# A change to a kernel

A Trainium2 kernel in Tile. Each change is traced through the code before it is run; then its result is given, and at the end why.

## The kernel

This version passes the check below. Parts that the changes do not touch are left out, as marked.

~~~python
from contextlib import ExitStack
import concourse.bass as bass
import concourse.tile as tile
from concourse import mybir
from concourse._compat import with_exitstack
F32 = mybir.dt.float32
I32 = mybir.dt.int32
AF = mybir.ActivationFunctionType
ALU = mybir.AluOpType
AX = mybir.AxisListType
P = 128
NEG = -9000000000000000.0
@with_exitstack
def gat_kernel(
    ctx: ExitStack,
    tc: tile.TileContext,
    xT,
    xn,
    xkvT,
    qT,
    adj,
    wsT,
# ... lines 23 to 33 left out
):
    nc = tc.nc
    B, F, N = xT.shape
    NG, L = adj.shape[3], adj.shape[4]
    H, DH = 16, 32
    C = F // P
    HL = P // DH
    NT = N // P
    BM = B * NG
    S = 2 * NG
    W = H * S
    ND = NG - 1
    WD = H * 2 * ND
    R = P // HL
    SCALE = float(1.0 / DH**0.5)
    PSUM = bass.MemoryType.PSUM
    DRAM = bass.MemoryType.DRAM
    const = ctx.enter_context(tc.tile_pool(name="const", bufs=1))
    dram = ctx.enter_context(tc.tile_pool(name="dram", bufs=1, space=DRAM))
    load = ctx.enter_context(tc.tile_pool(name="load", bufs=2))
    sfp = ctx.enter_context(tc.tile_pool(name="sfp", bufs=3))
    msk = ctx.enter_context(tc.tile_pool(name="msk", bufs=2))
    ps_s = ctx.enter_context(tc.tile_pool(name="ps_s", bufs=2, space=PSUM))
    ps_acc = ctx.enter_context(tc.tile_pool(name="ps_acc", bufs=4, space=PSUM))
    ctx.enter_context(tc.manual_schedule())
    ws_v = const.tile([P, C, F], F32, name="ws_v")
    qw = const.tile([P, C, B], F32, name="qw")
    bo = const.tile([P, C], F32, name="bo")
    wb_sb = const.tile([P, L], F32, name="wb_sb")
    bb_sb = const.tile([P, 1], F32, name="bb_sb")
    kvn = const.tile([P, C, BM], F32, name="kvn")
    g0 = const.tile([P, C, WD], F32, name="g0")
    zero = const.tile([P, HL * 2 * DH], F32, name="zero")
    cq_d = dram.tile([B, H, 2, NG], F32, name="cq_d")
    vw_d = dram.tile([2, C, BM, P], F32, name="vw_d")
    bd_d = dram.tile([C, B, 32, HL, 2, DH], F32, name="bd_d")
    g_d = dram.tile([C * C, P, B - 2, WD // C], F32, name="g_d")
    g1_d = dram.tile([C * C, P, WD // C], F32, name="g1_d")
    nz_d = dram.tile([B, N], F32, name="nz_d")
    xs, xns, rss, adjs, nzs, sfs, cqs, gs, vds = {}, {}, {}, {}, {}, {}, {}, {}, {}
    adds, fulls, wts, outs, held, sf_ps, conds, prods = {}, {}, {}, [], [None] * 3, {}, {}, {}
    def load_x(b):
        xs[b] = load.tile([P, C, N], F32, tag="x", name=f"x{b}", bufs=3)
        nc.sync.dma_start(xs[b], xT[b].rearrange("(c p) n -> p c n", p=P))
    def load_xn(b, h):
        t = xns[b, h] = load.tile([P, 2, F], F32, tag="xn", name=f"xn{b}_{h}")
        nc.sync.dma_start(t, xn[b].rearrange("(p j) f -> p j f", j=4)[:, 2 * h : 2 * h + 2])
    def load_adj(b, h):
        t = adjs[b, h] = load.tile([P, 2, S * L], I32, tag="adj", name=f"adj{b}_{h}", bufs=3)
        nc.sync.dma_start(
            t, adj[b, h * 2 * P : (h + 1) * 2 * P].rearrange("(t p) d m l -> p t (d m l)", p=P)
        )
    def load_cq(b):
        cqs[b] = load.tile([P, HL, S], F32, tag="cq", name=f"cq{b}")
        for a in range(HL):
            nc.sync.dma_start(
                cqs[b][bass.ts(a, R)].rearrange("p h m -> p (h m)"),
                cq_d[b : b + 1, bass.ts(a, HL)].rearrange("b h d m -> b (h d m)").partition_broadcast(R),
            )
    def load_keys(b):
        gs[b] = gp.tile([P, C, WD], F32, tag="g", name=f"g{b}")
        src = g1_d if b == 1 else g_d[:, :, b - 2]
        nc.sync.dma_start(gs[b].rearrange("p c (a w) -> p (c a) w", a=C), src.rearrange("x p w -> p x w"))
    def load_values(b):
        vds[b] = gp.tile([P, HL, 2, DH], F32, tag="vd", name=f"vd{b}", bufs=1)
        for c in range(C):
            nc.sync.dma_start(
                vds[b][bass.ts(c, 32)].rearrange("p e i g -> p (e i g)"), bd_d[c, b].rearrange("r e i g -> r (e i g)")
            )
    def clear_blocks(zero):
        nc.sync.dma_start(
            bd_d.rearrange("c b r e i g -> (c b r) (e i g)").rearrange("(n p) w -> p n w", p=P),
            zero.unsqueeze(1).to_broadcast([P, C * B * 32 // P, HL * 2 * DH]),
        )
    def blocks():
        bb = bd_d.rearrange("c b r e i g -> (c b) r e i g")
        vv = vw_d.rearrange("d c (b m) (e g) -> d (c b) m e g", m=NG, e=HL)
        for e in range(HL):
            for i in range(2):
                j = (e * S) // 32 + i
                for d in range(2):
                    lo = max(e * S + d * NG, 32 * j)
                    hi = min(e * S + (d + 1) * NG, 32 * j + 32)
                    if lo < hi:
                        m, r = lo - e * S - d * NG, lo - 32 * j
                        nc.sync.dma_start(bb[:, r : r + hi - lo, e, i], vv[d, :, m : m + hi - lo, e])
    def row_sum(b, j):
        if j == 0:
            rss[b] = msk.tile([P, 4], F32, tag="rs", name=f"rs{b}")
        t = xns[b, j // 2]
        nc.scalar.activation(t[:, j % 2], t[:, j % 2], AF.Identity, accum_out=rss[b][:, j : j + 1])
    def row_mask(b, queue=nc.sync):
        t = msk.tile([P, 4], F32, tag="nz4", name=f"nz4_{b}")
        nc.vector.tensor_scalar(t, rss[b], 0.0, None, ALU.not_equal)
        queue.dma_start(nz_d[b].rearrange("(p j) -> p j", j=4), t)
    def load_nz(b, queue=nc.sync):
        nzs[b] = load.tile([P, N], F32, tag="nz", name=f"nz{b}")
        queue.dma_start(nzs[b], nz_d[b : b + 1].partition_broadcast(P))
    def row_sums(b):
        t = rss[b] = load.tile([P, 2, F], F32, tag="xn", name=f"rx{b}")[:, 0]
        nc.gpsimd.tensor_add(t, xs[b][:, 0], xs[b][:, 1])
        for k in range(2, C):
            nc.gpsimd.tensor_add(t, t, xs[b][:, k])
    def row_flags(b):
        ps = ps_acc.tile([P, 512], F32, tag="acc", name=f"ps_nz{b}")
        nc.tensor.matmul(ps[:, :N], ones, rss[b], start=True, stop=True)
        nzs[b] = load.tile([P, N], F32, tag="nz", name=f"nz{b}")
        nc.vector.tensor_scalar(nzs[b], ps[:, :N], 0.0, None, ALU.not_equal)
    def self_feat(b, f, h, parts=((0, range(C)), (1, range(C)))):
        lo, hi = max(NG, h * N // 2), (h + 1) * N // 2
        for i, ks in parts:
            if (i, ks[0]) == (0, 0):
                if (f, h) == (0, 0):
                    sfs[b] = sfp.tile([P, C, N], F32, tag="sf", name=f"sf{b}")
                    nc.scalar.copy(sfs[b][:, :, :NG], kvn[:, :, bass.ts(b, NG)])
                held[0] = ps_acc.tile([P, 512], F32, tag="acc", name=f"ps_sf{b}_{f}{h}")
            for k in ks:
                for a in range(HL):
                    nc.tensor.matmul(
                        held[0][bass.ts(a, R), i * N // 2 : i * N // 2 + hi - lo],
                        ws_v[:, k, bass.ds((2 * f + i) * P + a * R, R)], xs[b][:, k, lo:hi],
                        start=(k == 0), stop=(k == C - 1),
                    )
            if (i, ks[-1]) == (1, C - 1):
                sf_ps[b, f, h] = held[0]
    def self_copy(b, f, h):
        lo, hi = max(NG, h * N // 2), (h + 1) * N // 2
        ps = sf_ps.pop((b, f, h))
        for i in range(2):
            nc.vector.scalar_tensor_tensor(
                sfs[b][:, 2 * f + i, lo:hi], nzs[b][:, lo:hi], qw[:, 2 * f + i, b : b + 1],
                ps[:, i * N // 2 : i * N // 2 + hi - lo], ALU.mult, ALU.add,
            )
    def mask_mul(b, h):
        a = adjs[b, h]
        p = prods[b, h] = msk.tile([P, 2 * S, L + 1], F32, tag="prod", name=f"prod{b}_{h}", bufs=1)
        nc.scalar.copy(p[:, :, :L], a.rearrange("p t (m l) -> p (t m) l", l=L))
        nc.gpsimd.tensor_mul(p[:, :, :L], p[:, :, :L], wb_sb.unsqueeze(1).to_broadcast([P, 2 * S, L]))
    def mask_count(b, h):
        a = adjs[b, h]
        cond = msk.tile([P, 2 * S], F32, tag="cond", name=f"cond{b}_{h}")
        nc.vector.tensor_reduce(cond, a.rearrange("p t (m l) -> p (t m) l", l=L), AX.X, ALU.add)
        nc.gpsimd.tensor_scalar(prods[b, h][:, :, L], cond, 0.0, NEG, ALU.is_le, ALU.mult)
    def mask_sum(b, h):
        add = conds[b, h] = msk.tile([P, 2 * S], F32, tag="add", name=f"add{b}_{h}")
        nc.vector.tensor_reduce(add, prods.pop((b, h)), AX.X, ALU.add)
        adds[b, h] = msk.tile([P, 2, HL, S], F32, tag="both", name=f"both{b}_{h}")
    def mask_spread(b, h, quarters=range(4)):
        add = conds[b, h]
        for a in quarters:
            for g in range(HL):
                r = bass.ts(g, R)
                nc.scalar.copy(adds[b, h][bass.ts(a, R), :, g], add[r].rearrange("p (t m) -> p t m", t=2))
    def mask_add(b, h):
        mask_sum(b, h)
        mask_spread(b, h)
    def full_add(b, nt):
        f = fulls[b, nt] = msk.tile([P, H * S], F32, tag="full", name=f"full{b}_{nt}").rearrange(
            "p (g h m) -> p g h m", g=HL, m=S
        )
        shape = [P, HL, HL, S]
        nc.gpsimd.tensor_add(
            f, cqs[b].unsqueeze(1).to_broadcast(shape),
            adds[b, nt // 2][:, nt % 2].unsqueeze(2).to_broadcast(shape),
        )
    def scores(b, nt, g, bank):
        keys = gs[b].rearrange("p c (a w) -> p c a w", a=HL)
        for j in range(2):
            for k in range(C):
                for a in range(HL):
                    nc.tensor.matmul(
                        bank[bass.ts(a, R), bass.ts(j, WD // HL)],
                        sfs[b][:, k, bass.ds(nt * P + (2 * g + j) * R, R)], keys[:, k, a],
                        start=(k == 0), stop=(k == C - 1),
                    )
    def softmax_view(f):
        return f.rearrange("p (a g) h (d m) -> p a (g h d) m", a=2, m=NG)
    full = [P, 2, H, NG]
    def weigh(b, nt, ps):
        f = softmax_view(fulls.pop((b, nt)))
        nc.vector.tensor_add(
            f[:, :, :, 1:], ps[:, :, : WD // 2].rearrange("p g (h m) -> p g h m", m=ND), f[:, :, :, 1:]
        )
        mx = ps[:, 0, WD // 2 : WD // 2 + 2 * H].rearrange("p (g h) -> p g h", g=2)
        nc.vector.tensor_reduce(mx, f, AX.X, ALU.max)
        s = soft.tile(full, F32, tag="s", name=f"s{b}_{nt}", bufs=3)
        nc.vector.tensor_sub(s, f, mx.unsqueeze(3).to_broadcast(full))
        return s
    def expo(s):
        sw = s.rearrange("p a h m -> p (a h m)")
        nc.scalar.activation(sw, sw, AF.Exp)
    def weigh_half(b, nt, bank, s, a):
        f = softmax_view(fulls[b, nt])[:, a]
        nc.vector.tensor_add(
            f[:, :, 1:], bank[:, : WD // 2].rearrange("p (h m) -> p h m", m=ND), f[:, :, 1:]
        )
        mx = bank[:, WD // 2 : WD // 2 + H]
        nc.vector.tensor_reduce(mx, f, AX.X, ALU.max)
        nc.vector.tensor_sub(s[:, a], f, mx.unsqueeze(2).to_broadcast([P, H, NG]))
        nc.scalar.activation(s[:, a], s[:, a], AF.Exp)
    def normal_half(b, nt, s, a, engine):
        sm = soft.tile([P, H], F32, tag="smh", name=f"sm{b}_{nt}{a}")
        nc.vector.tensor_reduce(sm, s[:, a], AX.X, ALU.add)
        nc.vector.reciprocal(sm, sm)
        engine.tensor_mul(s[:, a], s[:, a], sm.unsqueeze(2).to_broadcast([P, H, NG]))
    def turn_half(b, nt, s, a):
        nc.vector.transpose(
            wts[b][:, nt, bass.ts(a, W // 2)], s[:, a].rearrange("p h m -> p (h m)")
        )
    def normal(b, nt, s):
        sm = soft.tile([P, 2, H], F32, tag="sm", name=f"sm{b}_{nt}")
        nc.vector.tensor_reduce(sm, s, AX.X, ALU.add)
        nc.vector.reciprocal(sm, sm)
        nc.gpsimd.tensor_mul(s, s, sm.unsqueeze(3).to_broadcast(full))
    def turn(b, nt, s):
        if nt == 0:
            wts[b] = work.tile([P, NT, W], F32, tag="wt", name=f"wt{b}")
        nc.vector.transpose(wts[b][:, nt], s.rearrange("p a h m -> p (a h m)"))
    def attend(b, banks, tiles=slice(0, NT), start=True, stop=True):
        wt = wts[b][:, tiles].rearrange("p t (g w) -> p (t g) w", g=HL)
        for i in range(2):
            for e in range(HL):
                j = e * S // 32 + i
                for a in range(HL):
                    r = bass.ts(a, R)
                    nc.tensor.matmul(
                        banks[a][bass.ts(e, DH)].rearrange("p (t n) -> p t n", n=32),
                        vds[b][r, e, i], wt[r, :, bass.ts(j, 32)],
                        start=start and i == 0, stop=stop and i == 1,
                    )
    def finish(b, o, banks):
        for c in range(C):
            nc.vector.tensor_add(o[:, c], banks[c], sfs[b][:, c])
        for c in range(C):
            nc.scalar.activation(o[:, c], o[:, c], AF.Relu, bias=bo[:, c : c + 1])
    def residual(b, c, o):
        nc.gpsimd.tensor_add(o[:, c], o[:, c], xs[b][:, c])
        outs.append((b, c, o))
    def store():
        for b, c, o in outs:
            nc.sync.dma_start(out[b, bass.ts(c, P)], o[:, c])
        outs.clear()
    with tc.tile_pool(name="setup", bufs=1) as sp:
        wq_sb = sp.tile([P, 2, C, F], F32, name="wq_sb")
        wo_sb = sp.tile([P, 2, C, F], F32, name="wo_sb")
        khD = sp.tile([P, 2 * C, B * ND], F32, name="khD")
        kvT = sp.tile([P, C, BM], F32, name="kvT")
        q_sb = sp.tile([P, C, B], F32, name="q_sb")
        sel = sp.tile([P, B], F32, name="sel")
        bs_sb = sp.tile([P, C], F32, name="bs_sb")
        bk_sb = sp.tile([P, 2, C], F32, name="bk_sb")
        bq_sb = sp.tile([P, 2, C], F32, name="bq_sb")
        bo_sb = sp.tile([P, 2, C], F32, name="bo_sb")
        bqw = sp.tile([P, 2, C], F32, name="bqw")
        bqbd = sp.tile([P, 2, C, DH], F32, name="bqbd")
        ones = sp.tile([P, P], F32, name="ones")
        br_sb = sp.tile([P, F], F32, name="br_sb")
        ws_q = load.tile([P, C, F], F32, tag="x", name="ws_q", bufs=3)
        wk_sb = [sfp.tile([P, C, F], F32, tag="sf", name=f"wk{d}") for d in range(2)]
        with tc.tile_pool(name="setup_k", bufs=1) as sk:
            xkv = sk.tile([P, C, BM], F32, name="xkv")
            nzk = sk.tile([P, BM], F32, name="nzk")
            rsk = sk.tile([P, BM], F32, name="rsk")
            nc.vector.memset(ones, 1.0)
            ps_q = ps_s.tile([P, 2, 512], F32, tag="s", name="ps_q4")
            nc.vector.memset(ps_q[:, 0], 0.0)
            nc.vector.memset(bqbd, 0.0)
            nc.gpsimd.memset(zero, 0.0)
            nc.gpsimd.memset(sel, 0.0)
            for k in range(C):
                nc.gpsimd.affine_select(
                    out=sel, in_=sel, pattern=[[-1, B]], compare_op=ALU.not_equal, fill=1.0,
                    base=-k * DH, channel_multiplier=1,
                )
            warm = ps_acc.tile([P, 512], F32, tag="acc", name="ps_warm")
            for _ in range(7):
                nc.tensor.matmul(warm[:, :P], ones, ones, start=True, stop=True)
            def rows(sb, src, queue=nc.sync):
                queue.dma_start(sb, src.rearrange("(c p) f -> p c f", p=P))
            def kv_rows(k, queue=nc.sync):
                rows(xkv[:, k : k + 1], xkvT[bass.ts(k, P)])
                rows(ws_v[:, k : k + 1], wsT[bass.ts(k, P)], queue)
            kv_rows(0, nc.scalar)
            kv_rows(1, nc.scalar)
# ... lines 318 to 337 left out
            load_adj(0, 1)
            nc.gpsimd.tensor_add(rsk, xkv[:, 0], xkv[:, 1])
            for k in range(2, C):
                nc.gpsimd.tensor_add(rsk, rsk, xkv[:, k])
            kv_ps = [ps_acc.tile([P, 512], F32, tag="acc", name=f"ps_kv{fc}") for fc in range(C)]
            def kv_terms(fc, k):
                nc.tensor.matmul(
                    kv_ps[fc][:, :BM], ws_v[:, k, bass.ts(fc, P)], xkv[:, k],
                    start=(k == 0), stop=(k == C - 1),
                )
# ... lines 348 to 350 left out
            for k in range(C):
                nc.tensor.matmul(
                    ps_q[bass.ds(k * DH, B), 0], q_sb[:, k], ws_q[:, k], start=True, stop=True
                )
            q4 = sk.tile([P, F], F32, name="q4")
# ... lines 356 to 360 left out
            ps = ps_s.tile([P, 2, 512], F32, tag="s", name="ps_q")
# ... lines 362 to 372 left out
            for fc in range(C):
                qp = sk.tile([P, B, NG], F32, tag="qp", name=f"qp{fc}", bufs=4)
                engine = nc.gpsimd if fc else nc.vector
                engine.tensor_mul(
                    qp, nzk.rearrange("p (b m) -> p b m", m=NG),
                    qw[:, fc].unsqueeze(2).to_broadcast([P, B, NG]),
                )
                nc.vector.tensor_add(
                    kvn[:, fc], kv_ps[fc][:, :BM], qp.rearrange("p b m -> p (b m)")
                )
                nc.scalar.activation(kvT[:, fc], kvn[:, fc], AF.Identity, bias=bs_sb[:, fc : fc + 1])
            row_sums(0)
            def key_rows(d, jc):
                ps = ps_acc.tile([P, 512], F32, tag="acc", name=f"ps_k{d}{jc}")
                for k in range(C):
                    nc.tensor.matmul(
                        ps[:, :BM], wk_sb[d][:, k, bass.ts(jc, P)], kvT[:, k],
                        start=(k == 0), stop=(k == C - 1),
                    )
                p3 = ps[:, :BM].rearrange("p (b m) -> p b m", m=NG)
                kh0 = msk.tile([P, B], F32, tag="kh0", name=f"kh0{d}{jc}", bufs=4)
                nc.scalar.activation(kh0, p3[:, :, 0], AF.Identity, bias=bk_sb[:, d, jc : jc + 1])
                nc.vector.scalar_tensor_tensor(
                    khD[:, d * C + jc].rearrange("p (b m) -> p b m", m=ND), p3[:, :, 1:],
                    bk_sb[:, d, jc : jc + 1], kh0.unsqueeze(2).to_broadcast([P, B, ND]),
                    ALU.add, ALU.subtract,
                )
            def bias_terms(d, c):
                t = msk.tile([P, H * S], F32, tag="full", name=f"bqt{d}{c}")[:, :F]
                nc.vector.scalar_tensor_tensor(
                    t, wq_sb[:, d, c], 1.0, br_sb, ALU.mult, ALU.mult, accum_out=bqw[:, d, c : c + 1],
                )
            def biases():
                nc.vector.tensor_add(bqw, bqw, bq_sb)
                for hl in range(HL):
                    nc.vector.tensor_scalar(
                        bqbd[bass.ts(hl, DH), :, :, hl], bqw[bass.ts(hl, DH)], SCALE, None, ALU.mult
                    )
                nc.vector.tensor_add(bo, bo_sb[:, 0], bo_sb[:, 1])
                nc.vector.tensor_add(bo, bo, bs_sb)
        with tc.tile_pool(name="setup_g", bufs=4) as sg:
            def bias_scores(d):
                ps = ps_acc.tile([P, 512], F32, tag="acc", name=f"ps_c{d}")
                for c in range(C):
                    nc.tensor.matmul(
                        ps[bass.ts(c, DH), : B * ND], bqbd[:, d, c], khD[:, d * C + c],
                        start=True, stop=True,
                    )
                if d == 0:
                    stages["c"] = load.tile([P, 2, F], F32, tag="xn", name="c")
                    nc.gpsimd.memset(stages["c"][:, :, :BM], 0.0)
                t = stages["c"][:, d, :BM]
                nc.scalar.copy(
                    t.rearrange("p (b m) -> p b m", m=NG)[:, :, 1:],
                    ps[:, : B * ND].rearrange("p (b m) -> p b m", m=ND),
                )
                nc.gpsimd.tensor_add(t, t, bb_sb.to_broadcast([P, BM]))
                for c in range(C):
                    nc.gpsimd.dma_start(
                        cq_d[:, bass.ts(c, HL), d].rearrange("b h m -> h b m"),
                        t[c * DH : c * DH + HL].rearrange("p (b m) -> p b m", m=NG),
                    )
            def values(t, ds, k):
                rows = min(P, BM - t * P)
                if k == 0:
                    held[1 + t // 2] = ps_acc.tile([P, 512], F32, tag="acc", name=f"ps_v{t}{ds[0]}")
                ps = held[1 + t // 2]
                for i, d in enumerate(ds):
                    nc.tensor.matmul(
                        ps[bass.ds(i * rows, rows)], kvT[:, k, bass.ds(t * P, rows)], wo_sb[:, d, k],
                        start=(k == 0), stop=(k == C - 1),
                    )
                if k == C - 1:
                    v = msk.tile([P, H * S], F32, tag="full", name=f"v{t}{ds[0]}")[:, :F]
                    nc.vector.tensor_copy(v, ps)
                    for i, d in enumerate(ds):
                        nc.gpsimd.dma_start(
                            vw_d[d, :, bass.ds(t * P, rows)].rearrange("c r w -> r c w"),
                            v[bass.ds(i * rows, rows)].rearrange("p (c w) -> p c w", c=C),
                        )
            stages = {}
            HB = B // 2
            def keys(runs):
                pairs = [ps_s.tile([P, 2, 512], F32, tag="s", name=f"ps_g{runs[0]}{i}") for i in range(2)]
# ... lines 457 to 467 left out
                for fc, hg, d, lo, hi in runs:
                    n = (hi - lo) * HB * ND
                    if (fc, hg) not in stages:
                        stages[fc, hg] = sg.tile([P, B, HL, 2, ND], F32, tag="st", name=f"st{fc}{hg}")
# ... lines 472 to 488 left out
            def self_step(b, f, h, i, k):
                self_feat(b, f, h, ((i, (k,)),))
                if (i, k) == (1, C - 1):
                    self_copy(b, f, h)
# ... lines 493 to 516 left out
            for n, runs in enumerate(bursts):
# ... lines 518 to 525 left out
                first = n if first is None else first
                for kind in plan[n - first] if n - first < len(plan) else ():
                    f, args = steps[kind].pop(0)
                    f(*args)
                if n == 7:
                    mask_mul(0, 0)
                if n == 8:
                    mask_count(0, 0)
                if n == 10:
                    mask_sum(0, 0)
                    load_cq(0)
                if n == 11:
                    row_sums(1)
                if 10 < n < 15:
                    mask_spread(0, 0, (n - 11,))
                if n == 15:
                    mask_mul(0, 1)
                if n == 16:
                    mask_count(0, 1)
                if n == 18:
                    full_add(0, 0)
    soft = ctx.enter_context(tc.tile_pool(name="soft", bufs=2))
    gp = ctx.enter_context(tc.tile_pool(name="gp", bufs=2))
    work = ctx.enter_context(tc.tile_pool(name="work", bufs=2))
    ident = ctx.enter_context(tc.tile_pool(name="one", bufs=1)).tile([P, P], F32, name="ident")
    gs[0] = g0
    with tc.manual_schedule():
        load_keys(1)
        def put_self(banks, lo, hi, q):
            nc.tensor.matmul(
                banks[q][:, : (hi - lo) * P], ident, biased[:, q, lo * P : hi * P], start=True, stop=False
            )
        prev = None
        o = None
        banks = None
        for b in range(B):
            def ahead(nt):
                if nt < 2:
                    return ((b, nt, 1),) if b + nt > 0 else ()
                return ((b + 1, 0, 0), (b + 1, 1, 0)) if nt == 3 and b + 1 < B else ()
            if b == 1:
                nc.gpsimd.memset(ident, 0.0)
                nc.gpsimd.affine_select(
                    out=ident, in_=ident, pattern=[[-1, P]], compare_op=ALU.not_equal, fill=1.0,
                    base=0, channel_multiplier=1,
                )
            for nt in range(NT):
                store()
                if nt == 0 and 0 < b < B - 1:
                    load_x(b + 1)
                if nt == 1:
# ... lines 577 to 585 left out
                if nt == 2:
                    if b == 0:
                        blocks()
                    if 0 < b < B - 1:
                        load_nz(b + 1)
                        load_keys(b + 1)
                if nt == (3 if b + 1 < B else 2):
                    if 0 < b < B - 1:
                        load_adj(b + 1, 1)
                    load_values(b)
                if b == B - 1 and nt == 2:
                    full_add(b, NT - 1)
                if nt == 1:
                    mask_add(b, 1)
                if nt == 3 and b + 1 < B:
                    mask_add(b + 1, 0)
                if nt == 2 and b + 1 < B:
                    mask_mul(b + 1, 0)
                if prev is not None and (nt != 2 or b == 0):
                    normal(*prev)
                final = b == B - 1 and nt == NT - 1
                if final:
                    ps = [ps_acc.tile([P, 512], F32, tag="acc", name=f"ps_s{b}_{nt}{g}") for g in range(2)]
                else:
                    pair = ps_s.tile([P, 2, 512], F32, tag="s", name=f"ps_s{b}_{nt}")
                    ps = [pair[:, g] for g in range(2)]
                for part in ahead(nt):
                    self_feat(*part)
                if nt == 2 and b > 0:
                    banks = [ps_acc.tile([P, 512], F32, tag="acc", name=f"ps_o{b - 1}_{q}") for q in range(4)]
                    attend(b - 1, banks)
                    o = work.tile([P, C, N], F32, tag="o", name=f"o{b - 1}")
                    finish(b - 1, o, banks)
                    normal(*prev)
                if final:
                    o_last = gp.tile([P, C, WD], F32, tag="g", name=f"o{b}")[:, :, :N]
                    pair = ps_s.tile([P, 2, 512], F32, tag="s", name=f"ps_o{b}_0")
                    most = [pair[:, q] for q in range(2)]
                    most += [ps_acc.tile([P, 512], F32, tag="acc", name=f"ps_o{b}_{q}") for q in (2, 3)]
                for g in range(2):
                    scores(b, nt, g, ps[g])
                if final:
                    for q in range(4):
                        put_self(most, 0, NT - 1, q)
                if nt == 0 and b > 0:
                    mask_mul(b, 1)
                    mask_count(b, 1)
                if nt == 2 and b + 1 < B:
                    mask_count(b + 1, 0)
                for part in ahead(nt):
                    self_copy(*part)
                if b == B - 1 and nt < 2:
                    if nt == 0:
                        biased = work.tile([P, C, N], F32, tag="o", name="biased")
                    for c in (2 * nt, 2 * nt + 1):
                        nc.scalar.activation(biased[:, c], sfs[b][:, c], AF.Identity, bias=bo[:, c : c + 1])
                if final:
                    s = soft.tile(full, F32, tag="s", name=f"s{b}_{nt}", bufs=3)
                    weigh_half(b, nt, ps[0], s, 0)
                    residual(b - 1, 2 * nt - 4, o)
                    turn(*prev)
                    normal_half(b, nt, s, 0, nc.gpsimd)
                    weigh_half(b, nt, ps[1], s, 1)
                    turn_half(b, nt, s, 0)
                    normal_half(b, nt, s, 1, nc.vector)
                    turn_half(b, nt, s, 1)
                else:
                    s = weigh(b, nt, pair)
                    expo(s)
                    if prev is not None:
                        turn(*prev)
                if nt < NT - 1:
                    if (b, nt + 1) not in fulls:
                        full_add(b, nt + 1)
                    if b == B - 1 and nt < 2:
                        ns = slice(nt * (N - P), N)
                        for c in (2 * nt, 2 * nt + 1):
                            nc.gpsimd.tensor_add(biased[:, c, ns], biased[:, c, ns], xs[b][:, c, ns])
                elif b + 1 < B:
                    full_add(b + 1, 0)
                if nt >= 2 and b > 0:
                    if not final:
                        residual(b - 1, 2 * nt - 4, o)
                    residual(b - 1, 2 * nt - 3, o)
# ... lines 670 to 678 left out
        out_b = out[b].rearrange("(c p) n -> p c n", p=P)
        pair = ps_s.tile([P, 2, 512], F32, tag="s", name=f"ps_o{b}_0_2")
        rest = [pair[:, q] for q in range(2)]
        rest += [ps_acc.tile([P, 512], F32, tag="acc", name=f"ps_o{b}_{q}_2") for q in (2, 3)]
        for lo, hi, banks in ((0, NT - 1, most), (NT - 1, NT, rest)):
            if banks is rest:
                for q in range(4):
                    put_self(rest, lo, hi, q)
            attend(b, [t[:, : (hi - lo) * P] for t in banks], slice(lo, hi), False)
        def end(lo, hi, banks, q):
            ns = slice(lo * P, hi * P)
            nc.vector.tensor_max(o_last[:, q, ns], banks[q][:, : (hi - lo) * P], xs[b][:, q, ns])
        def send(c, lo, hi):
            nc.sync.dma_start(out_b[:, c : c + 2, lo * P : hi * P], o_last[:, c : c + 2, lo * P : hi * P])
        for q in range(2):
            end(0, NT - 1, most, q)
        send(0, 0, NT - 1)
        for q in (2, 3):
# ... lines 697 to 706 left out
def kernel(**inputs):
# ... lines 708 to 714 left out
    B, N, F = x.shape
    NG = 20
    def chunked(a):
        return np.moveaxis(a.reshape(*a.shape[:-1], F // P, P), -1, 0)
# ... lines 719 to 738 left out
    for name, a in host.items():
        a = np.ascontiguousarray(a)
        arrays[f"in_{name}"] = a
        args.append(nc.dram_tensor(f"in_{name}", a.shape, mybir.dt.from_np(a.dtype), kind="ExternalInput").ap())
    args.append(nc.dram_tensor("out_T", (B, F, N), F32, kind="ExternalOutput").ap())
# ... lines 744 to 748 left out
~~~

## The check

Each version is built for the chip and then run in the instruction-level simulator with its race detector on. The run must end, and the outputs must be finite and agree with the reference within bounds. A version can fail by a data race, a semaphore race, a deadlock, NaN or inf, wrong values, a read of memory that it has not written, or a refusal by the build. The simulator fills memory that was never written with NaN and refuses most reads of bytes that still belong to an earlier tile. Tile gives a tile its slot at its first write; tiles of one tag take their slots in the order in which the code first writes them, while other ready work may be reordered; a deadlock over slots is found when the kernel is built.

## Change 1, to the kernel above

~~~diff
--- before.py
+++ after.py
@@ -45,6 +45,7 @@
     ND = NG - 1
     WD = H * 2 * ND
     R = P // HL
+    HN = (N - NG) // 2
     SCALE = float(1.0 / DH**0.5)
     PSUM = bass.MemoryType.PSUM
     DRAM = bass.MemoryType.DRAM
@@ -54,9 +55,13 @@
     sfp = ctx.enter_context(tc.tile_pool(name="sfp", bufs=3))
     msk = ctx.enter_context(tc.tile_pool(name="msk", bufs=2))
     ps_s = ctx.enter_context(tc.tile_pool(name="ps_s", bufs=2, space=PSUM))
-    ps_acc = ctx.enter_context(tc.tile_pool(name="ps_acc", bufs=4, space=PSUM))
+    acc = {}
+    def bank(name, at=None):
+        tag = {} if at is None else {"bufs": 1}
+        return acc["pool"].tile([P, 512], F32, tag="acc" if at is None else f"acc{at}", name=name, **tag)
     ctx.enter_context(tc.manual_schedule())
     ws_v = const.tile([P, C, F], F32, name="ws_v")
+    ws_s = const.tile([P, 4, 2, F // 2], F32, name="ws_s")
     qw = const.tile([P, C, B], F32, name="qw")
     bo = const.tile([P, C], F32, name="bo")
     wb_sb = const.tile([P, L], F32, name="wb_sb")
@@ -72,6 +77,7 @@
     nz_d = dram.tile([B, N], F32, name="nz_d")
     xs, xns, rss, adjs, nzs, sfs, cqs, gs, vds = {}, {}, {}, {}, {}, {}, {}, {}, {}
     adds, fulls, wts, outs, held, sf_ps, conds, prods = {}, {}, {}, [], [None] * 3, {}, {}, {}
+    sums, parts, us = {}, {}, {}
     def load_x(b):
         xs[b] = load.tile([P, C, N], F32, tag="x", name=f"x{b}", bufs=3)
         nc.sync.dma_start(xs[b], xT[b].rearrange("(c p) n -> p c n", p=P))
@@ -124,7 +130,7 @@
         nc.scalar.activation(t[:, j % 2], t[:, j % 2], AF.Identity, accum_out=rss[b][:, j : j + 1])
     def row_mask(b, queue=nc.sync):
         t = msk.tile([P, 4], F32, tag="nz4", name=f"nz4_{b}")
-        nc.vector.tensor_scalar(t, rss[b], 0.0, None, ALU.not_equal)
+        nc.gpsimd.tensor_scalar(t, rss[b], 0.0, 0.0, ALU.is_equal, ALU.is_equal)
         queue.dma_start(nz_d[b].rearrange("(p j) -> p j", j=4), t)
     def load_nz(b, queue=nc.sync):
         nzs[b] = load.tile([P, N], F32, tag="nz", name=f"nz{b}")
@@ -135,7 +141,7 @@
         for k in range(2, C):
             nc.gpsimd.tensor_add(t, t, xs[b][:, k])
     def row_flags(b):
-        ps = ps_acc.tile([P, 512], F32, tag="acc", name=f"ps_nz{b}")
+        ps = bank(f"ps_nz{b}")
         nc.tensor.matmul(ps[:, :N], ones, rss[b], start=True, stop=True)
         nzs[b] = load.tile([P, N], F32, tag="nz", name=f"nz{b}")
         nc.vector.tensor_scalar(nzs[b], ps[:, :N], 0.0, None, ALU.not_equal)
@@ -144,9 +150,8 @@
         for i, ks in parts:
             if (i, ks[0]) == (0, 0):
                 if (f, h) == (0, 0):
-                    sfs[b] = sfp.tile([P, C, N], F32, tag="sf", name=f"sf{b}")
-                    nc.scalar.copy(sfs[b][:, :, :NG], kvn[:, :, bass.ts(b, NG)])
-                held[0] = ps_acc.tile([P, 512], F32, tag="acc", name=f"ps_sf{b}_{f}{h}")
+                    new_self(b)
+                held[0] = bank(f"ps_sf{b}_{f}{h}", 3 if (f, h) == (1, 1) else None)
             for k in ks:
                 for a in range(HL):
                     nc.tensor.matmul(
@@ -164,6 +169,76 @@
                 sfs[b][:, 2 * f + i, lo:hi], nzs[b][:, lo:hi], qw[:, 2 * f + i, b : b + 1],
                 ps[:, i * N // 2 : i * N // 2 + hi - lo], ALU.mult, ALU.add,
             )
+    def weight_sums():
+        (a11, a12), (a21, a22) = [[ws_v[:, 2 * j : 2 * j + 2, bass.ts(i, F // 2)] for j in range(2)] for i in range(2)]
+        s1, s2, s3, s4 = (ws_s[:, i] for i in range(4))
+        nc.gpsimd.tensor_add(s1, a21, a22)
+        nc.gpsimd.tensor_sub(s2, s1, a11)
+        nc.gpsimd.tensor_sub(s3, a11, a21)
+        nc.gpsimd.tensor_sub(s4, a12, s2)
+    def half(l):
+        return slice(NG + l * HN, NG + (l + 1) * HN)
+    def x_block(b, j, l):
+        return xs[b][:, 2 * j : 2 * j + 2, half(l)]
+    def x_sum(b, n):
+        t = sums[b, n] = xsum.tile([P, 2, HN], F32, tag=f"t{n}", name=f"t{b}_{n}")
+        one, two = {
+            1: lambda: (x_block(b, 0, 1), x_block(b, 0, 0)),
+            2: lambda: (x_block(b, 1, 1), sums[b, 1]),
+            3: lambda: (x_block(b, 1, 1), x_block(b, 0, 1)),
+            4: lambda: (x_block(b, 1, 0), sums[b, 2]),
+        }[n]()
+        nc.gpsimd.tensor_sub(t, one, two)
+    def product(b, n):
+        w, x = {
+            1: ((0, 0), lambda: x_block(b, 0, 0)),
+            2: ((0, 1), lambda: x_block(b, 1, 0)),
+            3: (3, lambda: x_block(b, 1, 1)),
+            4: ((1, 1), lambda: sums[b, 4]),
+            5: (0, lambda: sums[b, 1]),
+            6: (1, lambda: sums[b, 2]),
+            7: (2, lambda: sums[b, 3]),
+        }[n]
+        x = x()
+        if n == 1:
+            parts[b, "a"] = [bank(f"ps_a{b}_{i}", i) for i in range(2)]
+        if n == 2:
+            parts[b, "d"] = bank(f"ps_d{b}", 2)
+        if n == 5:
+            parts[b, "c"] = bank(f"ps_c{b}", 3)
+        for i in range(2):
+            for k in range(2):
+                for a in range(HL):
+                    at = i * P + a * R
+                    if isinstance(w, tuple):
+                        lhs = ws_v[:, 2 * w[1] + k, bass.ds(w[0] * F // 2 + at, R)]
+                    else:
+                        lhs = ws_s[:, w, k, bass.ds(at, R)]
+                    if n in (2, 3, 5):
+                        to = parts[b, "d" if n == 2 else "c"][bass.ts(a, R), bass.ts(i, HN)]
+                        start = k == 0 if n == 2 else (n, i, k) == (5, 0, 0)
+                        stop = k == 1 if n == 2 else (n, i, k) == (3, 1, 1)
+                    else:
+                        to = parts[b, "a"][i][bass.ts(a, R), :HN]
+                        start, stop = (n, k) == (1, 0), (n, k) == (4, 1)
+                    nc.tensor.matmul(to, lhs, x[:, k], start=start, stop=stop, skip_group_check=n != 2)
+    def partial(b, n, f, l, to=None):
+        if to is None:
+            to = us[b, n] = xsum.tile([P, 2, HN], F32, tag=f"u{n}", name=f"u{b}_{n}")
+        for i in range(2):
+            nc.vector.scalar_tensor_tensor(
+                to[:, i], nzs[b][:, half(l)], qw[:, 2 * f + i, b : b + 1], parts[b, "a"][i][:, :HN],
+                ALU.mult, ALU.add,
+            )
+    def block(b, f, l):
+        return sfs[b][:, 2 * f : 2 * f + 2, half(l)]
+    def joined(b, n, key, f, l):
+        nc.vector.tensor_add(
+            block(b, f, l), parts[b, key][:, : 2 * HN].rearrange("p (i n) -> p i n", i=2), us.pop((b, n))
+        )
+    def new_self(b):
+        sfs[b] = sfp.tile([P, C, N], F32, tag="sf", name=f"sf{b}")
+        nc.scalar.copy(sfs[b][:, :, :NG], kvn[:, :, bass.ts(b, NG)])
     def mask_mul(b, h):
         a = adjs[b, h]
         p = prods[b, h] = msk.tile([P, 2 * S, L + 1], F32, tag="prod", name=f"prod{b}_{h}", bufs=1)
@@ -196,15 +271,16 @@
             f, cqs[b].unsqueeze(1).to_broadcast(shape),
             adds[b, nt // 2][:, nt % 2].unsqueeze(2).to_broadcast(shape),
         )
-    def scores(b, nt, g, bank):
+    def scores(b, nt, g, bank, ks=range(C)):
         keys = gs[b].rearrange("p c (a w) -> p c a w", a=HL)
+        whole = len(ks) == C
         for j in range(2):
-            for k in range(C):
+            for k in ks:
                 for a in range(HL):
                     nc.tensor.matmul(
                         bank[bass.ts(a, R), bass.ts(j, WD // HL)],
                         sfs[b][:, k, bass.ds(nt * P + (2 * g + j) * R, R)], keys[:, k, a],
-                        start=(k == 0), stop=(k == C - 1),
+                        start=(k == 0 and (whole or j == 0)), stop=(k == C - 1 and (whole or j == 1)),
                     )
     def softmax_view(f):
         return f.rearrange("p (a g) h (d m) -> p a (g h d) m", a=2, m=NG)
@@ -273,7 +349,7 @@
         for b, c, o in outs:
             nc.sync.dma_start(out[b, bass.ts(c, P)], o[:, c])
         outs.clear()
-    with tc.tile_pool(name="setup", bufs=1) as sp:
+    with tc.tile_pool(name="setup", bufs=1) as sp, tc.tile_pool(name="ps_acc", bufs=4, space=PSUM) as acc["pool"]:
         wq_sb = sp.tile([P, 2, C, F], F32, name="wq_sb")
         wo_sb = sp.tile([P, 2, C, F], F32, name="wo_sb")
         khD = sp.tile([P, 2 * C, B * ND], F32, name="khD")
@@ -305,7 +381,7 @@
                     out=sel, in_=sel, pattern=[[-1, B]], compare_op=ALU.not_equal, fill=1.0,
                     base=-k * DH, channel_multiplier=1,
                 )
-            warm = ps_acc.tile([P, 512], F32, tag="acc", name="ps_warm")
+            warm = bank("ps_warm")
             for _ in range(7):
                 nc.tensor.matmul(warm[:, :P], ones, ones, start=True, stop=True)
             def rows(sb, src, queue=nc.sync):
@@ -339,7 +415,7 @@
             nc.gpsimd.tensor_add(rsk, xkv[:, 0], xkv[:, 1])
             for k in range(2, C):
                 nc.gpsimd.tensor_add(rsk, rsk, xkv[:, k])
-            kv_ps = [ps_acc.tile([P, 512], F32, tag="acc", name=f"ps_kv{fc}") for fc in range(C)]
+            kv_ps = [bank(f"ps_kv{fc}") for fc in range(C)]
             def kv_terms(fc, k):
                 nc.tensor.matmul(
                     kv_ps[fc][:, :BM], ws_v[:, k, bass.ts(fc, P)], xkv[:, k],
@@ -383,7 +459,7 @@
                 nc.scalar.activation(kvT[:, fc], kvn[:, fc], AF.Identity, bias=bs_sb[:, fc : fc + 1])
             row_sums(0)
             def key_rows(d, jc):
-                ps = ps_acc.tile([P, 512], F32, tag="acc", name=f"ps_k{d}{jc}")
+                ps = bank(f"ps_k{d}{jc}")
                 for k in range(C):
                     nc.tensor.matmul(
                         ps[:, :BM], wk_sb[d][:, k, bass.ts(jc, P)], kvT[:, k],
@@ -412,7 +488,7 @@
                 nc.vector.tensor_add(bo, bo, bs_sb)
         with tc.tile_pool(name="setup_g", bufs=4) as sg:
             def bias_scores(d):
-                ps = ps_acc.tile([P, 512], F32, tag="acc", name=f"ps_c{d}")
+                ps = bank(f"ps_c{d}")
                 for c in range(C):
                     nc.tensor.matmul(
                         ps[bass.ts(c, DH), : B * ND], bqbd[:, d, c], khD[:, d * C + c],
@@ -435,7 +511,7 @@
             def values(t, ds, k):
                 rows = min(P, BM - t * P)
                 if k == 0:
-                    held[1 + t // 2] = ps_acc.tile([P, 512], F32, tag="acc", name=f"ps_v{t}{ds[0]}")
+                    held[1 + t // 2] = bank(f"ps_v{t}{ds[0]}")
                 ps = held[1 + t // 2]
                 for i, d in enumerate(ds):
                     nc.tensor.matmul(
@@ -536,6 +612,8 @@
                     load_cq(0)
                 if n == 11:
                     row_sums(1)
+                if n == 13:
+                    weight_sums()
                 if 10 < n < 15:
                     mask_spread(0, 0, (n - 11,))
                 if n == 15:
@@ -544,9 +622,11 @@
                     mask_count(0, 1)
                 if n == 18:
                     full_add(0, 0)
+    acc["pool"] = ctx.enter_context(tc.tile_pool(name="ps_loop", bufs=1, space=PSUM))
     soft = ctx.enter_context(tc.tile_pool(name="soft", bufs=2))
     gp = ctx.enter_context(tc.tile_pool(name="gp", bufs=2))
     work = ctx.enter_context(tc.tile_pool(name="work", bufs=2))
+    xsum = ctx.enter_context(tc.tile_pool(name="xsum", bufs=1))
     ident = ctx.enter_context(tc.tile_pool(name="one", bufs=1)).tile([P, P], F32, name="ident")
     gs[0] = g0
     with tc.manual_schedule():
@@ -559,10 +639,7 @@
         o = None
         banks = None
         for b in range(B):
-            def ahead(nt):
-                if nt < 2:
-                    return ((b, nt, 1),) if b + nt > 0 else ()
-                return ((b + 1, 0, 0), (b + 1, 1, 0)) if nt == 3 and b + 1 < B else ()
+            more = b + 1 < B
             if b == 1:
                 nc.gpsimd.memset(ident, 0.0)
                 nc.gpsimd.affine_select(
@@ -597,22 +674,33 @@
                     full_add(b, NT - 1)
                 if nt == 1:
                     mask_add(b, 1)
-                if nt == 3 and b + 1 < B:
-                    mask_add(b + 1, 0)
-                if nt == 2 and b + 1 < B:
+                if nt == 2 and more:
                     mask_mul(b + 1, 0)
+                if nt == 3 and more:
+                    x_sum(b + 1, 4)
+                    mask_count(b + 1, 0)
                 if prev is not None and (nt != 2 or b == 0):
                     normal(*prev)
                 final = b == B - 1 and nt == NT - 1
                 if final:
-                    ps = [ps_acc.tile([P, 512], F32, tag="acc", name=f"ps_s{b}_{nt}{g}") for g in range(2)]
+                    ps = [bank(f"ps_s{b}_{nt}{g}", g) for g in range(2)]
                 else:
                     pair = ps_s.tile([P, 2, 512], F32, tag="s", name=f"ps_s{b}_{nt}")
                     ps = [pair[:, g] for g in range(2)]
-                for part in ahead(nt):
-                    self_feat(*part)
+                if b == 0 and nt == 1:
+                    self_feat(0, 1, 1)
+                if nt == 3 and more:
+                    product(b + 1, 6)
+                    new_self(b + 1)
+                    joined(b + 1, 1, "d", 0, 0)
+                    partial(b + 1, 2, 0, 1)
+                    mask_add(b + 1, 0)
+                if nt == 0 and b > 0:
+                    product(b, 4)
+                if nt == 1 and b > 0:
+                    joined(b, 2, "c", 0, 1)
                 if nt == 2 and b > 0:
-                    banks = [ps_acc.tile([P, 512], F32, tag="acc", name=f"ps_o{b - 1}_{q}") for q in range(4)]
+                    banks = [bank(f"ps_o{b - 1}_{q}", q) for q in range(4)]
                     attend(b - 1, banks)
                     o = work.tile([P, C, N], F32, tag="o", name=f"o{b - 1}")
                     finish(b - 1, o, banks)
@@ -621,19 +709,32 @@
                     o_last = gp.tile([P, C, WD], F32, tag="g", name=f"o{b}")[:, :, :N]
                     pair = ps_s.tile([P, 2, 512], F32, tag="s", name=f"ps_o{b}_0")
                     most = [pair[:, q] for q in range(2)]
-                    most += [ps_acc.tile([P, 512], F32, tag="acc", name=f"ps_o{b}_{q}") for q in (2, 3)]
-                for g in range(2):
-                    scores(b, nt, g, ps[g])
+                    most += [bank(f"ps_o{b}_{q}", q) for q in (2, 3)]
+                if nt == 0 and b > 0:
+                    for g in range(2):
+                        scores(b, nt, g, ps[g], range(2))
+                    partial(b, 4, 1, 0, block(b, 1, 0))
+                    joined(b, 3, "c", 1, 1)
+                    for g in range(2):
+                        scores(b, nt, g, ps[g], range(2, C))
+                    product(b, 3)
+                else:
+                    for g in range(2):
+                        scores(b, nt, g, ps[g])
+                if nt == 2 and more:
+                    product(b + 1, 1)
+                    product(b + 1, 2)
+                if nt == 3 and more:
+                    product(b + 1, 7)
+                    product(b + 1, 5)
                 if final:
                     for q in range(4):
                         put_self(most, 0, NT - 1, q)
                 if nt == 0 and b > 0:
                     mask_mul(b, 1)
                     mask_count(b, 1)
-                if nt == 2 and b + 1 < B:
-                    mask_count(b + 1, 0)
-                for part in ahead(nt):
-                    self_copy(*part)
+                if b == 0 and nt == 1:
+                    self_copy(0, 1, 1)
                 if b == B - 1 and nt < 2:
                     if nt == 0:
                         biased = work.tile([P, C, N], F32, tag="o", name="biased")
@@ -652,6 +753,10 @@
                 else:
                     s = weigh(b, nt, pair)
                     expo(s)
+                    if nt == 2 and more:
+                        partial(b + 1, 1, 0, 0)
+                    if nt == 3 and more:
+                        partial(b + 1, 3, 1, 1)
                     if prev is not None:
                         turn(*prev)
                 if nt < NT - 1:
@@ -661,8 +766,13 @@
                         ns = slice(nt * (N - P), N)
                         for c in (2 * nt, 2 * nt + 1):
                             nc.gpsimd.tensor_add(biased[:, c, ns], biased[:, c, ns], xs[b][:, c, ns])
-                elif b + 1 < B:
+                elif more:
                     full_add(b + 1, 0)
+                if nt == 0 and more:
+                    x_sum(b + 1, 1)
+                if nt == 1 and more:
+                    x_sum(b + 1, 2)
+                    x_sum(b + 1, 3)
                 if nt >= 2 and b > 0:
                     if not final:
                         residual(b - 1, 2 * nt - 4, o)
@@ -679,7 +789,7 @@
         out_b = out[b].rearrange("(c p) n -> p c n", p=P)
         pair = ps_s.tile([P, 2, 512], F32, tag="s", name=f"ps_o{b}_0_2")
         rest = [pair[:, q] for q in range(2)]
-        rest += [ps_acc.tile([P, 512], F32, tag="acc", name=f"ps_o{b}_{q}_2") for q in (2, 3)]
+        rest += [bank(f"ps_o{b}_{q}_2", q - 2) for q in (2, 3)]
         for lo, hi, banks in ((0, NT - 1, most), (NT - 1, NT, rest)):
             if banks is rest:
                 for q in range(4):
~~~

### Trace

1. The diff, hunk by hunk.
 - `HN = (N - NG) // 2`: the half width of the non-group columns.
 - `ps_acc` moves into the setup `with`. `bank()` takes tag `acc`, or `acc0..3` with `bufs=1`. `ws_s` [P,4,2,F//2] is added to `const`.
 - New dicts `sums`, `parts`, `us`. `row_mask` moves to gpsimd.
 - `row_flags` and `self_feat` use `bank`, and `new_self` is split out.
 - New `weight_sums`, `x_sum`, `product`, `partial`, `joined`: a seven-product block multiply.
 - `scores` gains `ks`, with start and stop over the whole bank.
 - Setup allocations are renamed to `bank`; `weight_sums()` runs at n==13.
 - Pools `ps_loop` and `xsum` are added.
 - In the loop, `ahead` is removed; `x_sum`, `product`, `partial` and `joined` are placed over nt 0..3, and `mask_count(b+1,0)` moves from nt 2 to nt 3.
 - `rest` takes `acc0` and `acc1`.

2. Sizes. `full = [P, 2, H, NG]` is copied into W = 640 columns, and `ws_v` [P,C,F] is sliced to C = 4 chunks. With F = N = 512, HN = 246, so `half(0)` = 20..265 and `half(1)` = 266..511. Two halves in one bank take 492 fp32 columns, 1968 bytes, under the 2 KiB bank limit.

3. Is the algebra right? s1 = A21+A22, s2 = s1-A11, s3 = A11-A21, s4 = A12-s2; t1 = B12-B11, t2 = B22-t1, t3 = B22-B12, t4 = B21-t2. The accumulator "a" runs through P1, +P6, +P7, +P4, and "c" through P5, +P3.
 - Block (0,0) = P1+P2: `partial 1` and "d".
 - Block (0,1) = P1+P6+P5+P3: `partial 2` and "c" after product 3.
 - Block (1,1) = P1+P6+P7+P5: `partial 3` and "c" before product 3.
 - Block (1,0) = P1+P6+P7+P4, where the reversed sign of t4 makes the plus correct.

 All four identities hold.

4. Written bits. In "c", `start` is true only for (5,0,0), in each of four quadrants. The Trainium skill's PSUM page says this clears the whole bank on the written quadrant, so i=1, k=0 finds clear bits and overwrites, and k=1 adds. Product 3 then adds on set bits. In "d", the i=0 group is finished before i=1 starts. In `scores` with halves, j=0, k=0 starts, j=1, k=0 overwrites, and k=2,3 add. The sums are right.

5. Can the single-buffer PSUM tags deadlock?
 - `acc0/1`: `ps_a{b+1}` is first written at (b, nt 2), after `finish(b-1)` has read `ps_o`. Its last read is `partial 4` at (b+1, nt 0), before the next `ps_o` at (b+1, nt 2).
 - `acc2`: written at nt 2, read by `joined 1` at nt 3.
 - `acc3`: `self_feat(0,1,1)` at (0, nt 1), `ps_c1` at (0, nt 3), read at (1, nt 1), then `ps_o`.

 Four `acc` banks plus two pairs of `ps_s` make 8. Each writer follows the previous reader in code order, so no cycle appears.

6. `xsum`, one buffer per tag. t1 for b+1 is written at (b, nt 0); its predecessor was last read by product 5 at (b-1, nt 3). t4 is written at nt 3 and read at the next nt 0. u1, u2 and u3 are each consumed before their next write. The input `xs[b+1]` is loaded at (b, nt 0) before `x_sum(b+1, 1)`, and for b = 0 `row_sums(1)` already reads `xs[1]` in setup.

7. Operand legality. `partial` and `joined` each take one PSUM tensor input on the vector engine. The new gpsimd work touches only SBUF. In `row_mask`, (rs == 0) == 0 equals rs != 0.

8. Space. `ws_s` adds 8192 bytes and `xsum` 7 × 1984 = 13888 bytes (1968 each, padded to a multiple of 32). L and B are set by inputs and lines not printed, so the total cannot be formed.

9. Who writes each part of `sfs[b]` before it is read? For b > 0 the writers are:
 - (b-1, nt 3): `new_self` writes columns 0..19 of all chunks, and `joined(b, 1, "d", 0, 0)` writes chunks 0,1, columns 20..265.
 - (b, nt 0): `partial(b, 4, 1, 0, block(b, 1, 0))` writes chunks 2,3, columns 20..265, and `joined(b, 3, "c", 1, 1)` writes chunks 2,3, columns 266..511.
 - (b, nt 1): `joined(b, 2, "c", 0, 1)` writes chunks 0,1, columns 266..511.

10. Readers, first `scores`. At nt 0 it reads columns 0..127: the first pass takes chunks 0,1, the second chunks 2,3 after `partial 4`. At nt 1, columns 128..255 are written. At nt 2, columns 256..383 follow `joined 2`. `finish(b)` comes an iteration later. These readers are covered.

11. The remaining reader is at b = B-1: `if b == B - 1 and nt < 2:` then `for c in (2 * nt, 2 * nt + 1): nc.scalar.activation(biased[:, c], sfs[b][:, c], AF.Identity, ...)`. At nt = 0, c is 0 and 1, over all 512 columns. Are columns 266..511 of chunks 0,1 written then? Their only writer is `joined(b, 2, "c", 0, 1)` under `if nt == 1 and b > 0`, one trip later. In the old code `ahead(0)` gave `(b, 0, 1)`, whose `self_copy` stood just before this loop and filled exactly those columns. The diff removes it and leaves the `biased` loop's chunk order alone, although f = 1 is now the half that completes first.

12. Could scheduling rescue it? The read precedes the write in the code, so dependency tracking orders the write after the read. No earlier write to those bytes of this tile exists. The slot in `sfp` (three buffers of tag `sf`) carries bytes of an older `sf` tile, or unwritten memory. The simulator refuses such a read on every schedule.

13. Weighing. The arithmetic, banks and slots hold as printed; space cannot be totalled. The certain fault is the scalar-engine read of `sfs[B-1][:, 0:2, 266:512]` at nt 0, before `joined(b, 2, "c", 0, 1)`. The forecast is a refused read of bytes not written for this tile, before any wrong value could reach the output.

Verdict before the run: it reads memory that it has not written, or goes out of bounds (chance of passing: 4 in 100).

### Result

The version read memory that it had not written, or went out of bounds.

~~~text
RuntimeError: Attempt to read data for sbuf tensor sf15_9502 (id: 694) accessed memory that's potentially conflicting with
  - sf12_7754 (line 240, id: 573)
~~~

## Trying a fix

Step 11 names the read: `sf15_9502` is `sfs[15]`, whose unwritten columns 266 to 511 of chunks 0 and 1 still belong to `sf12_7754`, three `sf` tiles earlier. The repair biases chunks 2 and 3 first and keeps each chunk's own range of `xs` additions.

~~~diff
--- before.py
+++ after.py
@@ -739,5 +739,5 @@
                     if nt == 0:
                         biased = work.tile([P, C, N], F32, tag="o", name="biased")
-                    for c in (2 * nt, 2 * nt + 1):
+                    for c in (2 - 2 * nt, 3 - 2 * nt):
                         nc.scalar.activation(biased[:, c], sfs[b][:, c], AF.Identity, bias=bo[:, c : c + 1])
                 if final:
@@ -764,6 +764,6 @@
                         full_add(b, nt + 1)
                     if b == B - 1 and nt < 2:
-                        ns = slice(nt * (N - P), N)
-                        for c in (2 * nt, 2 * nt + 1):
+                        ns = slice((1 - nt) * (N - P), N)
+                        for c in (2 - 2 * nt, 3 - 2 * nt):
                             nc.gpsimd.tensor_add(biased[:, c, ns], biased[:, c, ns], xs[b][:, c, ns])
                 elif more:
~~~

At nt 0 `partial(b, 4, ...)` and `joined(b, 3, ...)` have completed chunks 2 and 3; at nt 1 `joined(b, 2, ...)` has completed chunks 0 and 1. Chunks 0 and 1 still receive `xs` over all columns, chunks 2 and 3 over the last 128, as `end` needs. No tile or space is added. The remaining risk is a numeric or race fault after the old stopping point, or a left-out line that depends on the order. Chance of passing: 88 in 100.

The patched version passed the check.

The patched version passed, though it was not run on a chip. The run confirms that the new chunk order cures the fault: the program now reads finished features. The two hunks were tested only together. What is given up is an early start: chunks 0 and 1 get their bias and their full-width `xs` addition one trip later. "As `end` needs" rests, for chunks 2 and 3 and for the last 128 columns of chunks 0 and 1, on left-out lines 697 to 706.

## Why change 1 failed

The rule, from the check's text and the message: for most reads, a tile may be read only where it has itself been written.

Before the change, `self_copy` of `(b, 0, 1)` stood just ahead of the `biased` loop at nt = 0, so that chunks 0 and 1 were whole when it read them.

A chip (not run) would be harmed too: by the code's own order the activation would put batch 12's features into `biased`, which `put_self` feeds to the last batch's output.

The trace in hindsight. The forecast before the run was right, and step 11 decided it by setting the `biased` loop against the writer of the missing columns.

One detail in step 11 is false: the old copy "filled exactly those columns". With h = 1, `lo, hi` give 256..511, which contains 266..511 and ten columns more.

Step 12 left open "an older `sf` tile, or unwritten memory"; the message settles it as an older tile. Step 8 could not total the space; the build got through, so that doubt is settled. The accumulation, bank and slot arguments of steps 3 to 6 recount correctly, and the patched version keeps those lines.

To carry over. When a change reorders which pieces of a tile are computed first, list every reader of that tile, including special cases for the last trip, and check that each column it reads has been written earlier in code order.
